# A change to a kernel

A Trainium2 kernel in raw Bass. Each change is traced through the code before it is run; then its result is given, and at the end why.

## The inputs

From the reference program:

~~~python
kernel_name = 'mk_conv_seq_d4_conv_nchw256_r4_854a8d'
~~~

The reference program's inputs, by name, type and shape:

~~~text
x: float32 [8, 64, 32, 32]
L0_conv_ln1_scale: float32 [64]
L0_conv_ln1_bias: float32 [64]
L0_conv_w_qkv: float32 [64, 192]
L0_conv_b_qkv: float32 [192]
L0_conv_w_proj: float32 [64, 64]
L0_conv_b_proj: float32 [64]
L0_conv_rel_bias_table: float32 [225, 8]
L0_conv_ln2_scale: float32 [64]
L0_conv_ln2_bias: float32 [64]
L0_conv_w_mlp1: float32 [64, 256]
L0_conv_b_mlp1: float32 [256]
L0_conv_w_mlp2: float32 [256, 64]
L0_conv_b_mlp2: float32 [64]
L1_conv_bias: float32 [64]
L1_conv_up_filter: float32 [12, 12]
L1_conv_down_filter: float32 [12, 12]
L2_conv_W_in: float32 [8, 32]
L2_conv_W_x: float32 [16, 33]
L2_conv_W_dt: float32 [1, 16]
L2_conv_b_dt: float32 [16]
L2_conv_A_logs: float32 [16, 16]
L2_conv_Ds: float32 [16]
L2_conv_W_out: float32 [16, 8]
L2_conv_gn_w: float32 [64]
L2_conv_gn_b: float32 [64]
L3_conv_ln_w: float32 [64]
L3_conv_ln_b: float32 [64]
L3_conv_skip_scale: float32 [1]
L3_conv_proj_w: float32 [64, 64]
L3_conv_proj_b: float32 [64]
L3_conv_in_w: float32 [64, 16]
L3_conv_conv_w: float32 [32, 1, 4]
L3_conv_conv_b: float32 [32]
L3_conv_xproj_w: float32 [36, 32]
L3_conv_dt_w: float32 [32, 4]
L3_conv_dt_b: float32 [32]
L3_conv_A_log: float32 [32, 16]
L3_conv_Dp: float32 [32]
L3_conv_out_w: float32 [16, 32]
L3_conv_fc1_w: float32 [256, 64]
L3_conv_fc1_b: float32 [256]
L3_conv_fc2_w: float32 [64, 256]
L3_conv_fc2_b: float32 [64]
~~~

## The kernel

This version passes the check below. Parts that the changes do not touch are left out, as marked.

~~~python
from contextlib import ExitStack
import numpy as np
import concourse.bass as bass
from concourse import mybir
F32 = mybir.dt.float32
F32R = mybir.dt.float32r
ALU = mybir.AluOpType
ACT = mybir.ActivationFunctionType
AX = mybir.AxisListType
ds = bass.ds
B, C, H, W = 8, 64, 32, 32
P = 128
# ... lines 13 to 15 left out
COLS = BL * HW
N = 512
CHUNKS = COLS // N
WS = 8
HEADS = 8
HD = C // HEADS
WIN = WS * WS
# ... lines 23 to 40 left out
TOK = 8
# ... lines 42 to 49 left out
def wait(eng, sem, value):
    if isinstance(value, int) and value <= 0:
        return
    eng.wait_ge(sem, value)
def live(p, n):
    return not isinstance(p, int) or 0 <= p < n
# ... lines 56 to 125 left out
    sel = np.zeros((P, 16, P), np.float32)
    seln = np.zeros((P, 8, P), np.float32)
    ysel = np.zeros((P, 4, 32), np.float32)
# ... lines 129 to 145 left out
    inw, xp, cw = i["L3_conv_in_w"], i["L3_conv_xproj_w"], i["L3_conv_conv_w"]
# ... lines 147 to 178 left out
class Scope:
    def __init__(self, nc, ctx):
        self.nc, self.ctx = nc, ctx
    def sb(self, name, shape, dt=F32):
        return self.ctx.enter_context(self.nc.sbuf_tensor(name, shape, dt))
    def banks(self, name, n, shape=(P, N), dt=F32):
        return [self.ctx.enter_context(self.nc.psum_tensor(f"{name}{k}", list(shape), dt)) for k in range(n)]
    def sem(self, name):
        return self.nc.alloc_semaphore(name=name)
def fetch(nc, ctx, dram, groups, tag=""):
# ... lines 189 to 192 left out
        def _(sp):
            for group in groups:
                at, width = layout(CONST[group])
                t, loaded = m.sb(f"k_{group}{tag}", [P, width]), m.sem(f"k_{group}{tag}_in")
                sp.dma_start(t[:], dram["pack_" + group]).then_inc(loaded, 16)
                found[group] = {name: t[:, lo:hi] for name, (lo, hi) in at.items()}, loaded
    return found
def layernorm(nc, consts, tag, src, dst, scale_name, bias_name, arrived=None):
    with ExitStack() as ctx:
        m = Scope(nc, ctx)
        c, const_in = consts["ln"]
# ... lines 204 to 208 left out
        block = ctx.enter_context(nc.Block())
        @block.tensor
        def _(pe):
            pe.wait_ge(const_in, 16)
            for n in range(CHUNKS + 2):
                if n < CHUNKS:
                    if arrived is not None:
                        pe.wait_ge(arrived[n * N // HW], 16 * HALVES)
                    wait(pe, norm_done, n - DEEP + 1)
                    pe.matmul(center[n % DEEP][:], c["center"], src[:, n * N:(n + 1) * N], start=True,
                              stop=True).then_inc(centered, 1)
                if n >= 2:
                    k = n - 2
                    pe.wait_ge(squared, k + 1)
                    wait(pe, logged, k - DEEP + 1)
                    pe.matmul(var[k % DEEP][:], c["mean"], square[:, k % DEEP], start=True,
                              stop=True).then_inc(var_done, 1)
        @block.scalar
        def _(act):
            act.preload_act_table_set("natural_log_exp_and_others")
            for n in range(CHUNKS + 2):
                if n < CHUNKS:
                    act.wait_ge(centered, n + 1)
                    wait(act, var_done, n - DEEP + 1)
                    act.activation(square[:, n % DEEP], center[n % DEEP][:], ACT.Square).then_inc(squared, 1)
                if n >= 2:
                    k = n - 2
                    act.wait_ge(var_done, k + 1)
                    act.activation(lnv[:, k % 2], var[k % DEEP][:], ACT.Ln, bias=LN_EPS).then_inc(logged, 1)
                    act.wait_ge(logged, k + 1)
                    wait(act, norm_done, k - DEEP + 1)
                    act.activation(rstd[:, k % DEEP], lnv[:, k % 2], ACT.Exp, scale=-0.5).then_inc(rstd_done, 1)
        @block.vector
        def _(dve):
            dve.wait_ge(const_in, 16)
            for n in range(CHUNKS):
                dve.wait_ge(rstd_done, n + 1)
                dve.wait_ge(squared, n + 1)
                dve.tensor_tensor(normed[:, n % 2], center[n % DEEP][:], rstd[:, n % DEEP],
                                  ALU.mult).then_inc(norm_done, 1)
                dve.wait_ge(norm_done, n + 1)
                dve.tensor_scalar(dst[:, n * N:(n + 1) * N], normed[:, n % 2], c[scale_name], c[bias_name],
                                  ALU.mult, ALU.add).then_inc(out_done, 1)
# ... lines 252 to 256 left out
def mlp(nc, consts, tag, group, src, resid, dst, out=None):
    with ExitStack() as ctx:
        m = Scope(nc, ctx)
        c, const_in = consts[group]
        hidden, act_out, total = m.banks(tag + "hid", 4), m.sb(tag + "gelu", [P, 2, 4, N]), m.banks(tag + "tot", 2)
        bias = m.sb(tag + "bias", [P, 1])
# ... lines 263 to 266 left out
        block = ctx.enter_context(nc.Block())
        @block.sync
        def _(sp):
            if out is not None:
                for n in range(CHUNKS):
                    sp.wait_ge(res_done, n + 1)
                    bl, at = n * N // HW, n * N % HW
                    for h in range(HALVES):
                        sp.dma_start(out[h * BL + bl, :, at:at + N],
                                     dst[h * C:(h + 1) * C, n * N:(n + 1) * N]).then_inc(stored, 16)
                sp.wait_ge(stored, 16 * HALVES * CHUNKS)
        @block.tensor
        def _(pe):
# ... lines 280 to 300 left out
        def _(act):
            act.wait_ge(const_in, 16)
            act.activation(w1[:, 0], c["w1"], ACT.Copy).then_inc(w1_hi, 1)
            def high(n):
                wait(act, hid_done, 4 * (n - 1))
                for h in range(HALVES):
                    split(act, src[:, n * N:(n + 1) * N], parts[:, n % 2, h], h, False).then_inc(hi_done, 1)
            high(0)
            for n in range(CHUNKS):
                if n + 1 < CHUNKS:
                    high(n + 1)
                wait(act, tot_done, n - 1)
                for unit in range(4):
                    k = unit % 2
                    act.wait_ge(hid_done, 4 * n + unit + 1)
                    act.activation(act_out[:, n % 2, unit], hidden[unit][:], ACT.Gelu,
                                   bias=c["b1"][:, k:k + 1]).then_inc(gelu_done, 1)
        @block.vector
        def _(dve):
# ... lines 320 to 338 left out
def attention(nc, consts, dram, xn, x):
    with ExitStack() as ctx:
        m = Scope(nc, ctx)
        c, const_in = consts["attn"]
        rel = m.sb("relrow", [P, WIN, HEADS])
        bias = m.sb("relbias", [P, HEADS, WIN])
# ... lines 345 to 356 left out
        rel_in, bias_done, zeroed = (m.sem("a_" + x) for x in ("rel", "bias", "zeroed"))
# ... lines 358 to 362 left out
        LAG_V, LAG_K, LAG_S, LAG_E, LAG_T, LAG_TO, LAG_O, LAG_N, LAG_Y = 3, 3, 4, 5, 6, 6, 7, 8, 9
        UN, PEEL = 8, 16
        block = ctx.enter_context(nc.Block())
# ... lines 366 to 368 left out
        def _(sp):
            for half in range(HALVES):
                for ny in range(WS):
                    at = half * WIN + ny * WS
                    src = dram["rel"][0:1, 0:1]
                    src = bass.AP(src.tensor, ny * REL * HEADS, [[HEADS, WS], [REL * HEADS, WS], [1, WS * HEADS]])
                    sp.dma_start(rel[at:at + WS].rearrange("p (a b) h -> p a (b h)", a=WS), src).then_inc(rel_in, 16)
        @block.scalar
        def _(act):
# ... lines 378 to 407 left out
        def _(pe):
# ... lines 409 to 479 left out
        def _(dve):
# ... lines 481 to 485 left out
            def body(s, u):
# ... lines 487 to 528 left out
                if (u - LAG_Y) % R == R - 1 and live(p, PAIRS):
                    dve.wait_ge(y_done, p + 1)
                    cols = ds((p + 1 - R) * WIN, ROWCOLS)
                    dve.scalar_tensor_tensor(out=x[:, cols], in0=ps_y[:, 0:ROWCOLS], scalar=c["bp"], in1=x[:, cols],
                                             op0=ALU.add, op1=ALU.add).then_inc(x_done, R)
            skewed(dve, PAIRS, UN, PEEL, body)
        @block.gpsimd
        def _(pool):
            pool.memset(qs[:], 0.0).then_inc(zeroed, 1)
            pool.wait_ge(const_in, 16)
            def body(s, u):
                p = s - LAG_K
                if live(p, PAIRS):
# ... lines 542 to 544 left out
                    pool.tensor_tensor(keys[:, b],
                                       ks[:, par, None, w * WIN:(w + 1) * WIN].to_broadcast([P, HEADS, WIN]),
                                       c["kmask"][:, :, None].to_broadcast([P, HEADS, WIN]),
                                       ALU.mult).then_inc(keys_done, 1)
                p = s - LAG_S
                if live(p, PAIRS):
                    b = (u - LAG_S) % 2
                    pool.wait_ge(top_done, p + 1)
# ... lines 553 to 562 stand in the diff
        lin, rect, act_y = (m.sb(t, [P, 2, N]) for t in ("lin", "rect", "acty"))
        act_parts = m.sb("actparts", [P, 3, 2, N], F32R)
        tile_out, tile_tok = m.sb("tileout", [P, 2, N]), m.sb("tiletok", [P, 2, N])
        ps_up, ps_down, ps_t = m.banks("psup", 3), m.banks("psdown", 3), m.banks("pstr", 2)
        band_hi, band_lo, tp_done, pos_hi, tp_out, act_hi = (
# ... lines 568 to 573 stand in the diff
        block = ctx.enter_context(nc.Block())
        @block.tensor
        def _(pe):
            pe.wait_ge(const_in, 16)
# ... lines 578 to 584 left out
            def product(bank, way, k, parts, first, last):
                for n, (of_band, of_data) in enumerate(((0, 0), (0, 1), (1, 0))):
                    mm = pe.matmul(bank[:], band_parts[:, way, of_band, k * P:(k + 1) * P], parts[:, of_data],
                                   start=(first and n == 0), stop=(last and n == 2))
# ... lines 589 to 603 left out
            def back(t):
# ... lines 605 to 628 left out
        def _(act):
# ... lines 630 to 666 left out
        def _(dve):
            def put(t):
                dve.wait_ge(back_done, t + 1)
                dve.tensor_copy(x.rearrange("p (b t n) -> p t b n", b=BL, n=P)[:, t],
                                ps_t[0][:].rearrange("p (b n) -> p b n", b=BL)).then_inc(x_done, 1)
            for t in range(TILES):
                dve.wait_ge(pos_hi, t + 1)
                dve.tensor_tensor(pos[:, t, 1], ps_t[t % 2][:], pos[:, t, 0].bitcast(F32),
                                  ALU.subtract).then_inc(tp_out, 1)
            def low(j):
                dve.wait_ge(act_hi, j + 1)
                wait(dve, acc_done, j - 2)
                dve.tensor_tensor(act_parts[:, j % 3, 1], act_y[:, j % 2], act_parts[:, j % 3, 0].bitcast(F32),
                                  ALU.subtract).then_inc(act_done, 1)
            for j in range(UPB):
                dve.wait_ge(lin_done, j + 1)
                dve.scalar_tensor_tensor(out=rect[:, j % 2], in0=lin[:, j % 2], scalar=SLOPE, in1=lin[:, j % 2],
                                         op0=ALU.mult, op1=ALU.max).then_inc(rect_done, 1)
                dve.wait_ge(rect_done, j + 1)
                wait(dve, act_done, j - 1)
                dve.tensor_scalar(act_y[:, j % 2], rect[:, j % 2], CLAMP, -CLAMP, ALU.min,
# ... lines 688 to 693 stand in the diff
            low(UPB - 1)
            for t in range((UPB - 1 - KM - LAG - 2) // BLK + 1, TILES):
                put(t)
        @block.gpsimd
        def _(pool):
            for way in range(2):
                pool.wait_ge(band_hi, way + 1)
                pool.tensor_tensor(band_parts[:, way, 1], bands[way], band_parts[:, way, 0].bitcast(F32),
# ... lines 702 to 719 stand in the diff
    def on_vector(dve):
        dve.tensor_scalar(low[:], c["alog"], AMAX, None, ALU.min).then_inc(low_done, 1)
        dve.wait_ge(grown_done, 1)
        dve.tensor_scalar(neg[:], grown[:], -1.0, None, ALU.mult).then_inc(neg_done, 1)
    def on_scalar(act):
        act.wait_ge(low_done, 1)
        act.activation(grown[:], low[:], ACT.Exp).then_inc(grown_done, 1)
        act.wait_ge(neg_done, 1)
    return neg, on_vector, on_scalar
UNITS = 128
UNROLL2, PEEL2 = 16, 16
def skewed2(eng, body):
    for s in range(PEEL2):
        body(s, s)
    with eng.Fori(0, (UNITS - PEEL2) // UNROLL2) as r:
        for u in range(UNROLL2):
            body(r * UNROLL2 + (PEEL2 + u), u)
    for s in range(UNITS, UNITS + PEEL2):
        body(s, s % UNROLL2)
def scan2(nc, consts, x, xt, y, selr, ysel):
    with ExitStack() as ctx:
        m = Scope(nc, ctx)
        c, const_in = consts["l2"]
        NPX, PX = 2 * N // TOK, N // TOK
        wdt, bdt2, wskip = m.sb("s_wdtb", [P, P]), m.sb("s_bdt2", [P, 1]), m.sb("s_wskip", [P, HALVES, P])
        xp = m.sb("s_xp", [P, N])
        delta, du = m.sb("s_delta", [P, N]), m.sb("s_du", [P, N])
        ex, one, ln = (m.sb("s_" + t, [P, N]) for t in ("ex", "one", "ln"))
        negid = m.sb("s_negid", [P, P], F32R)
        parts_b, parts_c, parts_d, parts_u = (m.sb("s_parts" + t, [P, 2, 2, N], F32R) for t in "bcdu")
        fore, aft = m.sb("s_fore", [P, 2, NPX, TOK]), m.sb("s_aft", [P, 2, NPX, TOK])
        ahead, back = (m.sb("s_" + t, [P, 4, 2 * N]) for t in ("ahead", "back"))
        prod = m.sb("s_prod", [P, 2, 2 * N])
        bs, cs = m.sb("s_bs", [P, 2, 2, N]), m.sb("s_cs", [P, 4, 2, N])
        ps_d, ps_u, feed = (m.banks("s_p" + t, 1, (P, 2 * N))[0] for t in ("d", "u", "feed"))
        ps_m, ps_y = (m.banks("s_p" + t, 1)[0] for t in "my")
        ready, zeroed = (m.sem("s_" + t) for t in ("ready", "zeroed"))
        xp_ps, xp_done, dt_ps, b_ps, c_ps, away_done, relu_done, ex_done, one_done, ln_done, grown_done, off_done, \
            log_done, delta_done, du_done, b_rest, c_rest = (m.sem("s_" + t) for t in (
                "xpps", "xpd", "dtps", "bps", "cps", "awayd", "relud", "exd", "oned", "lnd", "grownd", "offd",
                "logd", "deltad", "dud", "brest", "crest"))
        hi_d, hi_u, hi_b, hi_c, lo_d, lo_u, lo_b, lo_c = (
            m.sem("s_" + t) for t in ("hid", "hiu", "hib", "hic", "lod", "lou", "lob", "loc"))
        d_ps, fore_done, aft_done, u_rep, fed, ahead_done, back_done, prod_done, b_rep, b_copied, c_rep, \
# ... lines 764 to 769 stand in the diff
        block = ctx.enter_context(nc.Block())
        def place(u):
            u %= UNROLL2
# ... lines 773 to 779 stand in the diff
                        rows = slice(image // 4 * 64, image // 4 * 64 + 64)
                        mm = pe.matmul(bank, selr[rows, sel * P:(sel + 1) * P], parts[rows, part], start=(part == 0),
                                       stop=(part == 1), tile_position=(image // 4 * 64, 0))
                return mm
            def body(s, u):
                k, par, gi = u % 8, u // 8, s - u % 8
                p, v = s - LAG_D, u - LAG_D
                if live(p, UNITS):
                    half, j, g = place(v)
                    if v % 8 == 0:
                        pe.wait_ge(lo_u, p + 8)
                    wait(pe, fed, p)
                    spread((ps_u[:, 0:N], ps_u[:, N:2 * N]), (2 * j + g, 2 * j + 8 + g), (j, j + 4),
                           parts_u[:, half]).then_inc(u_rep, 1)
                if k in (3, 4) and live(s, UNITS):
# ... lines 795 to 797 left out
                if live(p, UNITS):
                    if v % 8 == 0:
                        pe.wait_ge(lo_d, p + 8)
                    wait(pe, fore_done, p)
                    wait(pe, aft_done, p)
                    spread((ps_d[:, 0:N], ps_d[:, N:2 * N]), (2 * j + g, 2 * j + 8 + g), (j, j + 4),
                           parts_d[:, half]).then_inc(d_ps, 1)
                q, w = s - LAG_B, u - LAG_B
                def states(i):
# ... lines 807 to 809 left out
                    if i == 1:
                        pe.wait_ge((b_copied, c_copied)[second], q - second + 1)
                    else:
                        if isinstance(q, int) and q == 0:
                            pe.wait_ge(lo_c, 8)
                        if 1 <= k <= 4 and live(s, UNITS):
                            pe.wait_ge((xp_done, relu_done, lo_b, lo_c)[k - 1], gi + 8)
                        if second:
                            pe.wait_ge(b_copied, q + 1)
                        else:
                            wait(pe, c_copied, q)
                    image = j + 4 * i
                    for part in range(2):
                        mm = pe.matmul(ps_m[:], selr[:, (16 + image) * P:(17 + image) * P],
                                       (parts_b, parts_c)[second][:, half, part], start=(part == 0), stop=(part == 1))
                    mm.then_inc((b_rep, c_rep)[second], 1)
                if live(q, UNITS):
                    states(0)
                o = s - LAG_Y
                if live(o, UNITS):
                    _, j, g = place(u - LAG_Y)
                    if (u - LAG_Y) % 8 == 0:
                        wait(pe, y_done, o)
                        off = 8 * o if isinstance(o, int) else o * 8
                        for h in range(HALVES):
# ... lines 835 to 841 stand in the diff
                            mm = pe.matmul(ps_y[quad * 32:(quad + 1) * 32].rearrange(
                                               "p (b h n) -> p h b n", h=HALVES, n=PX)[:, j % 2, j // 2::2],
                                           ysel[:, (2 * odd + g) * 32:(2 * odd + g + 1) * 32],
                                           terms[:, 2 * quad + odd], start=False, stop=(odd == 1 and g == 1),
                                           tile_position=(0, quad * 32), skip_group_check=True)
                    mm.then_inc(y_part, 1)
                if live(q, UNITS):
                    states(1)
                if k < 4 and live(s, UNITS):
                    if live(q, UNITS):
                        if w % 2:
                            pe.wait_ge(c_copied, q + 1)
                        else:
                            pe.wait_ge(b_copied, q + 2)
                    if k == 0:
# ... lines 857 to 862 stand in the diff
                        pe.wait_ge(relu_done, gi + 8)
                        pe.matmul(ps_m[:], c["wb"], xp[:], start=True, stop=True).then_inc(b_ps, 8)
                    if k == 3:
                        pe.wait_ge(lo_b, gi + 8)
                        pe.matmul(ps_m[:], c["wc"], xp[:], start=True, stop=True).then_inc(c_ps, 8)
            skewed2(pe, body)
        @block.scalar
# ... lines 870 to 878 stand in the diff
                    off = (o - 7) * 8
                    act.activation(y[:].rearrange("p h (b n) -> p b h n", n=HW)[:, :, :, ds(off, PX)],
                                   ps_y[:].rearrange("p (b h n) -> p b h n", h=HALVES, n=PX),
                                   ACT.Copy).then_inc(y_done, 8)
                p, v = s - LAG_D, u - LAG_D
                q, w = s - LAG_B, u - LAG_B
                rates = ps_d[:].rearrange("p (n t) -> p n t", t=TOK)
                def states(i):
                    second, buf = w % 2, w % (4 + 4 * (w % 2)) // 2
                    if live(q, UNITS):
                        act.wait_ge((b_rep, c_rep)[second], q - second + i + 1)
                        if second:
                            wait(act, prod_done, q - 7)
                        else:
                            wait(act, fed, q - 2)
                        act.activation((bs, cs)[second][:, buf, i], ps_m[:],
                                       ACT.Copy).then_inc((b_copied, c_copied)[second], 1)
                if k in (3, 4) and live(s, UNITS):
                    act.wait_ge((b_rest, c_rest)[k - 3], gi + 8)
                    act.activation((parts_b, parts_c)[k - 3][:, par, 1], ps_m[:],
                                   ACT.Copy).then_inc((lo_b, lo_c)[k - 3], 8)
                if live(p, UNITS):
                    b, g = v % 2, place(v)[2]
                    act.wait_ge(d_ps, p + 1)
                    wait(act, ahead_done, p - 1)
                    act.activation(fore[:, b, :, 1:], rates[:, :, 1:], ACT.Exp,
                                   scale=aneg[:, g:g + 1]).then_inc(fore_done, 1)
                states(0)
                if live(p, UNITS):
# ... lines 908 to 913 stand in the diff
                if k == 0:
                    act.wait_ge(xp_ps, gi + 8)
                    wait(act, c_ps, gi)
                    wait(act, du_done, gi)
                    act.activation(xp[:].rearrange("p (n t) -> p n t", t=TOK),
                                   ps_m[:].rearrange("p (t n) -> p n t", t=TOK), ACT.Copy).then_inc(xp_done, 8)
                if k == 1:
                    act.wait_ge(dt_ps, gi + 8)
                    wait(act, delta_done, gi)
                    act.activation(ex[:], ps_m[:], ACT.Abs, bias=bdt2[:, 0:1]).then_inc(away_done, 8)
                    wait(act, du_done, gi)
                    wait(act, hi_d, gi)
                    wait(act, lo_d, gi)
# ... lines 927 to 954 stand in the diff
            dve.wait_ge(const_in, 16)
            dve.tensor_scalar(wdt[:], c["wdt"], c["wx0"], None, ALU.mult).then_inc(ready, 1)
            dve.tensor_scalar(bdt2[:], c["bdt"], 2.0, None, ALU.mult).then_inc(ready, 1)
            for h in range(HALVES):
                dve.scalar_tensor_tensor(out=wskip[:, h], in0=c["wxp"][:, h * P:(h + 1) * P], scalar=2.0,
                                         in1=c["dskrow"], op0=ALU.mult, op1=ALU.mult).then_inc(ready, 1)
            dve.tensor_copy(negid[:], c["negid"]).then_inc(ready, 1)
            a_on_vector(dve)
            dve.wait_ge(zeroed, 2)
            def body(s, u):
                p, v = s - LAG_A, u - LAG_A
                if live(p, UNITS):
                    b, buf = v % 2, v % 4 // 2
                    dve.wait_ge(u_rep, p + 1)
                    if v % 2 == 0:
                        dve.wait_ge(b_copied, p + 2)
                    wait(dve, back_done, p)
                    dve.tensor_tensor(feed[:], ps_u[:], bs[:, buf].rearrange("p i n -> p (i n)"),
                                      ALU.mult).then_inc(fed, 1)
                if live(p, UNITS):
                    f, a = fore[:, b].rearrange("p n t -> p (n t)"), aft[:, b].rearrange("p n t -> p (n t)")
                    dve.wait_ge(fed, p + 1)
                    dve.wait_ge(fore_done, p + 1)
                    wait(dve, prod_done, p - 3)
                    dve.tensor_tensor_scan(ahead[:, v % 4], f, feed[:], 0.0, ALU.mult, ALU.add).then_inc(ahead_done, 1)
                    dve.wait_ge(aft_done, p + 1)
# ... lines 981 to 999 stand in the diff
                    wait(pool, y_part, p - 1)
# ... lines 1001 to 1009 stand in the diff
                    pool.wait_ge(ln_done, gi + 8)
                    pool.tensor_tensor(ex[:], ln[:], ex[:], ALU.add).then_inc(log_done, 8)
# ... lines 1012 to 1029 stand in the diff
                                       ALU.subtract).then_inc(lo_u, 8)
            skewed2(pool, body)
def gated(nc, consts, tag, group, src, y, func, dst, sums=None):
    with ExitStack() as ctx:
        m = Scope(nc, ctx)
        c, const_in = consts[group]
        gate, gated_y = m.sb(tag + "gate", [P, 2, N]), m.sb(tag + "gy", [P, 2, HALVES, N])
        ps_z, ps_o = m.banks(tag + "psz", 3), m.banks(tag + "pso", 2)
        z_done, gate_done, gy_done, o_done, dst_done = (
            m.sem(tag + t) for t in ("zd", "gated", "gyd", "od", "dstd"))
        block = ctx.enter_context(nc.Block())
        units = [(n, h) for n in range(CHUNKS) for h in range(HALVES)]
        @block.tensor
        def _(pe):
            pe.wait_ge(const_in, 16)
            for k in range(len(units) + 2):
                if k < len(units):
                    n, h = units[k]
                    wait(pe, gate_done, k - 2)
                    pe.matmul(ps_z[k % 3][:], c["wz"][:, h * P:(h + 1) * P], src[:, n * N:(n + 1) * N], start=True,
                              stop=True).then_inc(z_done, 1)
                if k >= 2 and k % 2 == 1:
                    n = k // 2 - 1
                    pe.wait_ge(gy_done, k - 1)
                    wait(pe, dst_done, n - 1)
                    for h in range(HALVES):
                        mm = pe.matmul(ps_o[n % 2][h * C:(h + 1) * C], c["wo"], gated_y[:, n % 2, h], start=True,
                                       stop=True, tile_position=(0, h * C))
                    mm.then_inc(o_done, 1)
        @block.scalar
        def _(act):
            for k in range(len(units)):
                act.wait_ge(z_done, k + 1)
                wait(act, gy_done, k - 1)
                act.activation(gate[:, k % 2], ps_z[k % 3][:], func).then_inc(gate_done, 1)
        @block.vector
        def _(dve):
# ... lines 1067 to 1084 left out
def groupnorm(nc, consts, src, sums, x):
    with ExitStack() as ctx:
        m = Scope(nc, ctx)
        c, const_in = consts["l2post"]
# ... lines 1089 to 1096 left out
        block = ctx.enter_context(nc.Block())
        @block.tensor
        def _(pe):
            pe.wait_ge(const_in, 16)
            pe.wait_ge(total_done, 1)
            pe.matmul(ps_m[:], c["gavg"], total[:], start=True, stop=True).then_inc(mean_ps, 1)
            pe.wait_ge(square_done, BL)
            pe.matmul(ps_v[:], c["gavg"], square[:], start=True, stop=True).then_inc(var_ps, 1)
        @block.scalar
        def _(act):
            act.preload_act_table_set("natural_log_exp_and_others")
            act.wait_ge(mean_done, 1)
            for bl in range(BL):
                wait(act, square_done, bl)
                act.activation(spread[:], src[:, bl * HW:(bl + 1) * HW], ACT.Square, bias=means[:, bl:bl + 1],
                               accum_out=square[:, bl:bl + 1]).then_inc(square_done, 1)
            act.wait_ge(var_ps, 1)
            act.activation(lnv[:], ps_v[:], ACT.Ln, scale=1.0 / HW, bias=LN_EPS).then_inc(logged, 1)
            act.wait_ge(logged, 1)
            act.activation(rstd[:], lnv[:], ACT.Exp, scale=-0.5).then_inc(rstd_done, 1)
            act.wait_ge(gain_done, 1)
            act.wait_ge(offset_done, 1)
            for bl in range(BL):
                wait(act, x_done, bl - 1)
                act.activation(scaled[:, bl % 2], src[:, bl * HW:(bl + 1) * HW], ACT.Identity,
                               scale=gain[:, bl:bl + 1], bias=offset[:, bl:bl + 1]).then_inc(scaled_done, 1)
        @block.vector
        def _(dve):
# ... lines 1125 to 1140 left out
def convolve3(nc, consts, xn, xc):
    with ExitStack() as ctx:
        m = Scope(nc, ctx)
        c, const_in = consts["l3conv"]
# ... lines 1145 to 1148 left out
        folded_done, w_hi, w_lo, zeroed, hi_done, lo_done, conv_done, silu_done = (
            m.sem("c_" + t) for t in ("foldedd", "whi", "wlo", "zeroed", "hi", "lo", "convd", "silud"))
        block = ctx.enter_context(nc.Block())
# ... lines 1152 to 1155 left out
        def _(pe):
            pe.wait_ge(w_lo, 1)
            pe.wait_ge(zeroed, 1)
            for u, (n, h) in enumerate(units):
                bl, at = place(n)
                wait(pe, silu_done, u - 3)
                pe.wait_ge(lo_done, u + 1)
                for back in range(taps):
                    for part in range(2):
                        mm = pe.matmul(banks[u % 4][:], w[:, part, taps - 1 - back],
                                       parts[:, h, bl, at - back:at - back + N], start=(back == 0 and part == 0),
                                       stop=(back == taps - 1 and part == 1))
                mm.then_inc(conv_done, 1)
        @block.scalar
        def _(act):
            def high(n):
                bl, at = place(n)
                for h in range(HALVES):
                    split(act, xn[:, n * N:(n + 1) * N], parts[:, h, bl, at:at + N], h, False).then_inc(hi_done, 1)
            act.wait_ge(folded_done, taps)
            act.activation(w[:, 0], folded[:], ACT.Copy).then_inc(w_hi, 1)
            high(0)
            for u, (n, h) in enumerate(units):
                if h == 0 and n + 1 < CHUNKS:
                    high(n + 1)
                act.wait_ge(conv_done, u + 1)
                act.activation(xc[:, h, n * N:(n + 1) * N], banks[u % 4][:], ACT.Silu,
                               bias=c["convb"]).then_inc(silu_done, 1)
        @block.vector
        def _(dve):
            dve.wait_ge(const_in, 16)
            for k in range(taps):
                dve.tensor_tensor(folded[:, k], c["wxi"], c["convw"][:, k * P:(k + 1) * P],
                                  ALU.mult).then_inc(folded_done, 1)
            dve.memset(parts[:, :, :, 0:taps].bitcast(F32), 0.0).then_inc(zeroed, 1)
            dve.wait_ge(w_hi, 1)
            dve.tensor_tensor(w[:, 1], folded[:], w[:, 0].bitcast(F32), ALU.subtract).then_inc(w_lo, 1)
            for u, (n, h) in enumerate(units):
                bl, at = place(n)
                dve.wait_ge(hi_done, u + 1)
                split(dve, xn[:, n * N:(n + 1) * N], parts[:, h, bl, at:at + N], h, True).then_inc(lo_done, 1)
def project3(nc, consts, src, x, out, resid):
    with ExitStack() as ctx:
        m = Scope(nc, ctx)
        c, const_in = consts["l3post"]
        banks = m.banks("j_ps", 3)
        proj_done, out_done, resid_done = (m.sem("j_" + t) for t in ("projd", "outd", "residd"))
        block = ctx.enter_context(nc.Block())
        @block.tensor
        def _(pe):
            pe.wait_ge(const_in, 16)
            for n in range(CHUNKS):
                wait(pe, out_done, n - 2)
                pe.matmul(banks[n % 3][:], c["wpj"], src[:, n * N:(n + 1) * N], start=True,
                          stop=True).then_inc(proj_done, 1)
        @block.vector
        def _(dve):
            dve.wait_ge(const_in, 16)
            for n in range(CHUNKS):
                cols = slice(n * N, (n + 1) * N)
                dve.wait_ge(proj_done, n + 1)
                dve.scalar_tensor_tensor(out=out[:, cols], in0=banks[n % 3][:], scalar=c["pjb"], in1=x[:, cols],
                                         op0=ALU.add, op1=ALU.add).then_inc(out_done, 1)
        @block.gpsimd
        def _(pool):
            for n in range(CHUNKS):
                cols = slice(n * N, (n + 1) * N)
                pool.wait_ge(out_done, n + 1)
                pool.tensor_tensor(resid[:, cols], out[:, cols], x[:, cols], ALU.add).then_inc(resid_done, 1)
def scan3(nc, consts, xc, selr, ysel):
    with ExitStack() as ctx:
        m = Scope(nc, ctx)
        c, const_in = consts["l3"]
        wdt = m.sb("r_wdtb", [P, P])
        delta, du, grown = m.sb("r_delta", [P, N]), m.sb("r_du", [P, N]), m.sb("r_grown", [P, N])
        relu, ex, one, ln, bcf = (m.sb("r_" + t, [P, N]) for t in ("relu", "ex", "one", "ln", "bcf"))
        parts = m.sb("r_parts", [P, 2, 3, 2, N], F32R)
        decay = m.sb("r_decay", [P, 2, Q4, N])
        state, prod = m.sb("r_state", [P, 2, Q4, N]), m.sb("r_prod", [P, 2, Q4, N])
        carry = m.sb("r_carry", [P, Q4, Q4])
        bs, cs = m.sb("r_bs", [P, 2, Q4, N]), m.sb("r_cs", [P, 2, Q4, N])
# ... lines 1237 to 1239 left out
        dt_ps, bc_ps, away_done, relu_done, ex_done, one_done, ln_done, grown_done, off_done, log_done, delta_done, \
            du_done, bcf_done = (m.sem("r_" + t) for t in (
                "dtps", "bcps", "awayd", "relud", "exd", "oned", "lnd", "grownd", "offd", "logd", "deltad", "dud",
                "bcfd"))
        hi_d, hi_u, hi_bc, lo_d, lo_u, lo_bc = (m.sem("r_" + t) for t in ("hid", "hiu", "hibc", "lod", "lou", "lobc"))
        d_ps, decayed, u_rep, fed, scanned, multiplied, b_rep, c_rep, b_copied, c_copied, carried, y_part, y_done = (
# ... lines 1246 to 1248 left out
        LAG_B, LAG_D, LAG_U, LAG_Y = 2, 5, 6, 7
        DT, DU, BC = range(3)
        block = ctx.enter_context(nc.Block())
# ... lines 1252 to 1256 left out
        def _(pe):
# ... lines 1258 to 1327 left out
        def _(act):
# ... lines 1329 to 1393 left out
        def _(dve):
            dve.wait_ge(const_in, 16)
            a_on_vector(dve)
            def body(s, u):
                p, v = s - LAG_U, u - LAG_U
                if live(p, STEPS):
# ... lines 1400 to 1406 left out
                    def scan(q):
# ... lines 1408 to 1436 left out
        def _(pool):
# ... lines 1438 to 1481 left out
def load(nc, m, dram, x):
    arrived = [m.sem(f"x_in{bl}") for bl in range(BL)]
    with nc.Block() as block:
        @block.sync
        def _(sp):
            for bl in range(BL):
                for h in range(HALVES):
                    sp.dma_start(x[h * C:(h + 1) * C, bl * HW:(bl + 1) * HW],
                                 dram["x"][h * BL + bl]).then_inc(arrived[bl], 16)
    return arrived
def program(nc, dram, out):
    with ExitStack() as kept:
        m = Scope(nc, kept)
        x, y = m.sb("x_act", [P, COLS]), m.sb("y_inner", [P, HALVES, COLS])
        selr, ysel = m.sb("selr", [P, 24 * P], F32R), m.sb("ysel", [P, 4 * 32])
        arrived = load(nc, m, dram, x)
        with ExitStack() as scan_consts:
            consts = fetch(nc, scan_consts, dram, ["l2"])
            xt = Scope(nc, scan_consts).sb("x_tokens", [P, COLS])
            with ExitStack() as first_consts:
                consts |= fetch(nc, first_consts, dram, ["ln", "attn", "mlp0", "scan", "fir"])
                with nc.cleanup_on_exit(), ExitStack() as layer:
                    xn = Scope(nc, layer).sb("x_norm0", [P, COLS])
                    layernorm(nc, consts, "n1", x, xn, "ln1_scale", "ln1_bias", arrived)
                    attention(nc, consts, dram, xn, x)
# ... lines 1507 to 1514 stand in the diff
        with ExitStack() as scan_consts:
            consts = fetch(nc, scan_consts, dram, ["l3"])
            with ExitStack() as first_consts:
                consts |= fetch(nc, first_consts, dram, ["l2post", "ln", "l3conv"], "3")
                with nc.cleanup_on_exit(), ExitStack() as layer:
                    mem = Scope(nc, layer)
# ... lines 1521 to 1525 left out
            scan3(nc, consts, y[:].rearrange("p h n -> p (h n)"), selr, ysel)
        mixed = m.sb("mixed3", [P, COLS])
        consts = fetch(nc, kept, dram, ["l3post", "ln", "mlp3"], "4")
# ... lines 1529 to 1551 left out
~~~

## The check

Each version is built for the chip and then run in the instruction-level simulator with its race detector on. The run must end, and the outputs must be finite and agree with the reference within bounds. A version can fail by a data race, a semaphore race, a deadlock, NaN or inf, wrong values, a read of memory that it has not written, or a refusal by the build. The simulator fills memory that was never written with NaN and refuses most reads of bytes that still belong to an earlier tile.

## Change 1, to the kernel above

~~~diff
--- before.py
+++ after.py
@@ -553,10 +553,11 @@
                     pool.tensor_tensor(logit[:, b], logit[:, b], top[:, b, :, None].to_broadcast([P, HEADS, WIN]),
                                        ALU.subtract).then_inc(shifted, 1)
             skewed(pool, PAIRS, UN, PEEL, body)
-def antialiased(nc, consts, x, xt):
+def antialiased(nc, consts, x, xt, selr, ysel):
     with ExitStack() as ctx:
         m = Scope(nc, ctx)
         c, const_in = consts["fir"]
+        scan, scan_in = consts["scan"]
         bands = c["up"], c["down"]
         band_parts = m.sb("bandparts", [P, 2, 2, KM * P], F32R)
         pos = m.sb("pos", [P, TILES, 2, N], F32R)
@@ -568,6 +569,7 @@
             m.sem("f_" + t) for t in ("bandhi", "bandlo", "tp", "poshi", "tpout", "acthi"))
         up_done, lin_done, rect_done, clamped, act_done, acc_done, tile_done, back_done, x_done, tok_done, xt_done, split_done = (
             m.sem("f_" + t) for t in ("up", "lin", "rect", "clamped", "act", "acc", "tile", "back", "x", "tok", "xt", "split"))
+        copied = m.sem("f_copied")
         LAG = 3
         def sources(j):
             return [(t, j - BLK * t) for t in range(TILES) if 0 <= j - BLK * t < KM]
@@ -688,6 +690,15 @@
                                   ALU.max).then_inc(clamped, 1)
                 if j >= 1:
                     low(j - 1)
+                if j == 8:
+                    dve.wait_ge(scan_in, 16)
+                    dve.tensor_copy(selr[:, 0:8 * P], scan["sel"][:, 0:8 * P]).then_inc(copied, 1)
+                if j == 10:
+                    dve.tensor_copy(selr[:, 8 * P:16 * P], scan["sel"][:, 8 * P:16 * P]).then_inc(copied, 1)
+                if j == 12:
+                    dve.tensor_copy(selr[:, 16 * P:], scan["seln"]).then_inc(copied, 1)
+                if j == 14:
+                    dve.tensor_copy(ysel[:], scan["ysel"]).then_inc(copied, 1)
                 t, rest = divmod(j - KM - LAG - 2, BLK)
                 if rest == 0 and t >= 0:
                     put(t)
@@ -702,18 +713,6 @@
                                    ALU.subtract).then_inc(band_lo, 1)
 STEPS = 64
 UNROLL, PEEL = 8, 8
-def selectors(nc, consts, selr, ysel):
-    with ExitStack() as ctx:
-        m = Scope(nc, ctx)
-        c, const_in = consts["scan"]
-        copied = m.sem("z_copied")
-        block = ctx.enter_context(nc.Block())
-        @block.vector
-        def _(dve):
-            dve.wait_ge(const_in, 16)
-            dve.tensor_copy(selr[:, 0:16 * P], c["sel"]).then_inc(copied, 1)
-            dve.tensor_copy(selr[:, 16 * P:], c["seln"]).then_inc(copied, 1)
-            dve.tensor_copy(ysel[:], c["ysel"]).then_inc(copied, 1)
 def prepare_a(m, tag, c, blocks_of_a):
     low, grown, neg = (m.sb(tag + t, [P, blocks_of_a]) for t in ("alow", "agrown", "aneg"))
     low_done, grown_done, neg_done = (m.sem(tag + t) for t in ("alowd", "agrownd", "anegd"))
@@ -764,6 +763,7 @@
             c_copied, y_part, y_done = (m.sem("s_" + t) for t in (
                 "dps", "fored", "aftd", "urep", "fed", "aheadd", "backd", "prodd", "brepd", "bcop",
                 "crepd", "ccop", "ypart", "ydone"))
+        last_sum, last_done = m.sem("s_lasts"), m.sem("s_lastd")
         summed = [m.sem("s_summed" + t) for t in "01"]
         aneg, a_on_vector, a_on_scalar = prepare_a(m, "s_", c, 2)
         LAG_B, LAG_D, LAG_A, LAG_S, LAG_P, LAG_Y, LAG_E = 7, 8, 9, 10, 12, 13, 14
@@ -773,7 +773,7 @@
             return u // 8, (0, 2, 1, 3)[u % 8 // 2], u % 2
         @block.tensor
         def _(pe):
-            pe.wait_ge(ready, 5)
+            pe.wait_ge(const_in, 16)
             def spread(banks, sels, images, parts):
                 for part in range(2):
                     for bank, sel, image in zip(banks, sels, images):
@@ -835,7 +835,10 @@
                             px = x[:].rearrange("p (b n) -> p b n", n=HW)[:, :, ds(off, PX)]
                             pe.matmul(ps_y[:].rearrange("p (b h n) -> p h b n", h=HALVES, n=PX)[:, h], wskip[:, h], px,
                                       start=(h == 0), stop=False, skip_group_check=True)
-                    pe.wait_ge(prod_done, o + 1)
+                    if isinstance(o, int) and o == UNITS - 1:
+                        pe.wait_ge(last_done, 1)
+                    else:
+                        pe.wait_ge(prod_done, o + 1)
                     terms = prod[:, (u - LAG_Y) % 2].rearrange("p (n t) -> p t n", t=TOK)
                     for odd in range(2):
                         for quad in range(4):
@@ -857,6 +860,8 @@
                         pe.matmul(ps_m[:], c["wxp"][:, par * P:(par + 1) * P], xt[:, ds((s - u) * 32, N)],
                                   start=True, stop=True).then_inc(xp_ps, 8)
                     if k == 1:
+                        if isinstance(s, int) and s == 1:
+                            pe.wait_ge(ready, 5)
                         pe.wait_ge(xp_done, gi + 8)
                         pe.matmul(ps_m[:], wdt[:], xp[:], start=True, stop=True).then_inc(dt_ps, 8)
                     if k == 2:
@@ -870,9 +875,21 @@
         def _(act):
             act.preload_act_table_set("natural_log_exp_and_others")
             a_on_scalar(act)
-            act.wait_ge(zeroed, 2)
             def body(s, u):
                 k, par, gi = u % 8, u // 8, s - u % 8
+                first = isinstance(s, int) and s < 8
+                def increment():
+                    act.wait_ge(ex_done, gi + 8)
+                    act.activation(one[:], ex[:], ACT.Copy, bias=1.0).then_inc(one_done, 8)
+                def logarithm():
+                    act.wait_ge(one_done, gi + 8)
+                    act.activation(ln[:], one[:], ACT.Ln).then_inc(ln_done, 8)
+                    act.wait_ge(ln_done, gi + 8)
+                    act.activation(one[:], one[:], ACT.Copy, bias=-1.0).then_inc(grown_done, 8)
+                def high_u():
+                    act.wait_ge(du_done, gi + 8)
+                    wait(act, u_rep, gi - 8)
+                    act.activation(parts_u[:, par, 0], du[:], ACT.Copy).then_inc(hi_u, 8)
                 o = s - LAG_E
                 if (u - LAG_E) % 8 == 7 and live(o, UNITS):
                     act.wait_ge(y_part, o + 1)
@@ -908,6 +925,8 @@
                     wait(act, back_done, p - 1)
                     act.activation(aft[:, b, :, :TOK - 1], rates[:, :, :TOK - 1], ACT.Exp,
                                    scale=aneg[:, g:g + 1]).then_inc(aft_done, 1)
+                if isinstance(s, int) and s == 7:
+                    high_u()
                 states(1)
                 if not live(s, UNITS):
                     return
@@ -927,28 +946,27 @@
                     act.activation(delta[:], ps_m[:], ACT.Relu, bias=bdt2[:, 0:1]).then_inc(relu_done, 8)
                     act.wait_ge(away_done, gi + 8)
                     act.activation(ex[:], ex[:], ACT.Exp, scale=-1.0).then_inc(ex_done, 8)
+                if k == 1 and first:
+                    increment()
+                    logarithm()
                 if k == 2:
                     act.wait_ge(b_ps, gi + 8)
                     wait(act, b_rep, gi - 8)
                     act.activation(parts_b[:, par, 0], ps_m[:], ACT.Copy).then_inc(hi_b, 8)
-                    act.wait_ge(ex_done, gi + 8)
-                    act.activation(one[:], ex[:], ACT.Copy, bias=1.0).then_inc(one_done, 8)
+                    if not first:
+                        increment()
                 if k == 3:
                     act.wait_ge(c_ps, gi + 8)
                     wait(act, c_rep, gi - 8)
                     act.activation(parts_c[:, par, 0], ps_m[:], ACT.Copy).then_inc(hi_c, 8)
-                    act.wait_ge(one_done, gi + 8)
-                    act.activation(ln[:], one[:], ACT.Ln).then_inc(ln_done, 8)
-                    act.wait_ge(ln_done, gi + 8)
-                    act.activation(one[:], one[:], ACT.Copy, bias=-1.0).then_inc(grown_done, 8)
+                    if not first:
+                        logarithm()
                 if k == 5:
                     act.wait_ge(delta_done, gi + 8)
                     wait(act, d_ps, gi - 8)
                     act.activation(parts_d[:, par, 0], delta[:], ACT.Copy).then_inc(hi_d, 8)
-                if k == 6:
-                    act.wait_ge(du_done, gi + 8)
-                    wait(act, u_rep, gi - 8)
-                    act.activation(parts_u[:, par, 0], du[:], ACT.Copy).then_inc(hi_u, 8)
+                if k == 6 and not first:
+                    high_u()
             skewed2(act, body)
         @block.vector
         def _(dve):
@@ -981,19 +999,52 @@
                     wait(dve, summed[b], 8 * (p - b) - 16)
                     dve.tensor_tensor_scan(back[:, v % 4, ::-1], a[:, ::-1], feed[:, ::-1], 0.0, ALU.mult,
                                            ALU.add).then_inc(back_done, 1)
+                if isinstance(p, int) and p == UNITS - 1:
+                    dve.wait_ge(ahead_done, UNITS)
+                    dve.wait_ge(back_done, UNITS)
+                    dve.tensor_tensor(ahead[:, v % 4], ahead[:, v % 4], back[:, v % 4], ALU.add).then_inc(last_sum, 1)
+                    dve.wait_ge(last_sum, 1)
+                    dve.wait_ge(c_copied, UNITS)
+                    dve.wait_ge(y_part, UNITS - 2)
+                    dve.tensor_tensor(prod[:, 1], ahead[:, v % 4], cs[:, v % 8 // 2].rearrange("p i n -> p (i n)"),
+                                      ALU.mult).then_inc(last_done, 1)
+                if not (isinstance(s, int) and s < 8):
+                    return
+                if s == 4:
+                    dve.wait_ge(grown_done, 8)
+                    dve.tensor_tensor(ex[:], ex[:], one[:], ALU.subtract).then_inc(off_done, 8)
+                    dve.wait_ge(off_done, 8)
+                    dve.wait_ge(ln_done, 8)
+                    dve.tensor_tensor(ex[:], ln[:], ex[:], ALU.add).then_inc(log_done, 8)
+                    dve.wait_ge(log_done, 8)
+                    dve.wait_ge(relu_done, 8)
+                    dve.tensor_tensor(delta[:], delta[:], ex[:], ALU.add).then_inc(delta_done, 8)
+                if s == 5:
+                    dve.wait_ge(delta_done, 8)
+                    dve.wait_ge(xp_done, 8)
+                    dve.tensor_tensor(du[:], delta[:], xp[:], ALU.mult).then_inc(du_done, 8)
+                if s == 6:
+                    dve.wait_ge(hi_d, 8)
+                    dve.tensor_tensor(parts_d[:, 0, 1], delta[:], parts_d[:, 0, 0].bitcast(F32),
+                                      ALU.subtract).then_inc(lo_d, 8)
+                if s == 7:
+                    dve.wait_ge(hi_u, 8)
+                    dve.tensor_tensor(parts_u[:, 0, 1], du[:], parts_u[:, 0, 0].bitcast(F32),
+                                      ALU.subtract).then_inc(lo_u, 8)
             skewed2(dve, body)
         @block.gpsimd
         def _(pool):
-            for t in (fore, aft):
-                pool.memset(t[:], 0.0).then_inc(zeroed, 1)
+            pool.memset(fore[:, :, :, 0:1], 0.0).then_inc(zeroed, 1)
+            pool.memset(aft[:, :, :, TOK - 1:TOK], 0.0).then_inc(zeroed, 1)
             def body(s, u):
                 k, par, gi = u % 8, u // 8, s - u % 8
+                first = isinstance(s, int) and s < 8
                 p, v = s - LAG_P, u - LAG_P
                 f, z = s - LAG_S, u - LAG_S
-                if live(f, UNITS):
+                if live(f, UNITS - 1):
                     pool.wait_ge(ahead_done, f + 1)
                     pool.wait_ge(back_done, f + 1)
-                if live(p, UNITS):
+                if live(p, UNITS - 1):
                     b, buf = v % 2, v % 8 // 2
                     if v % 2 == 0:
                         pool.wait_ge(c_copied, p + 2)
@@ -1001,9 +1052,9 @@
                     pool.wait_ge(summed[b], 8 * (p - b) + 16)
                     pool.tensor_tensor(prod[:, b], ahead[:, v % 4], cs[:, buf].rearrange("p i n -> p (i n)"),
                                        ALU.mult).then_inc(prod_done, 1)
-                if live(f, UNITS):
+                if live(f, UNITS - 1):
                     pool.dma_start(ahead[:, z % 4], back[:, z % 4], accum_op=ALU.add).then_inc(summed[z % 2], 16)
-                if k == 4 and live(s, UNITS):
+                if k == 4 and live(s, UNITS) and not first:
                     pool.wait_ge(grown_done, gi + 8)
                     pool.tensor_tensor(ex[:], ex[:], one[:], ALU.subtract).then_inc(off_done, 8)
                     pool.wait_ge(off_done, gi + 8)
@@ -1012,18 +1063,18 @@
                     pool.wait_ge(log_done, gi + 8)
                     pool.wait_ge(relu_done, gi + 8)
                     pool.tensor_tensor(delta[:], delta[:], ex[:], ALU.add).then_inc(delta_done, 8)
-                if k == 5 and live(s, UNITS):
+                if k == 5 and live(s, UNITS) and not first:
                     pool.wait_ge(delta_done, gi + 8)
                     pool.wait_ge(xp_done, gi + 8)
                     wait(pool, hi_u, gi)
                     wait(pool, lo_u, gi)
                     pool.tensor_tensor(du[:], delta[:], xp[:], ALU.mult).then_inc(du_done, 8)
-                if k == 6 and live(s, UNITS):
+                if k == 6 and live(s, UNITS) and not first:
                     pool.wait_ge(hi_d, gi + 8)
                     wait(pool, d_ps, gi - 8)
                     pool.tensor_tensor(parts_d[:, par, 1], delta[:], parts_d[:, par, 0].bitcast(F32),
                                        ALU.subtract).then_inc(lo_d, 8)
-                if k == 7 and live(s, UNITS):
+                if k == 7 and live(s, UNITS) and not first:
                     pool.wait_ge(hi_u, gi + 8)
                     wait(pool, u_rep, gi - 8)
                     pool.tensor_tensor(parts_u[:, par, 1], du[:], parts_u[:, par, 0].bitcast(F32),
@@ -1507,8 +1558,7 @@
                     layernorm(nc, consts, "n2", x, xn, "ln2_scale", "ln2_bias")
                     mlp(nc, consts, "m0", "mlp0", xn, x, x)
                 with nc.cleanup_on_exit():
-                    antialiased(nc, consts, x, xt)
-                    selectors(nc, consts, selr, ysel)
+                    antialiased(nc, consts, x, xt, selr, ysel)
             with nc.cleanup_on_exit():
                 scan2(nc, consts, x, xt, y, selr, ysel)
         xn = m.sb("x_norm3", [P, COLS])
~~~

### Trace

1. Hunks in order.
   - `antialiased` gains `selr, ysel`, reads `consts["scan"]`, and allocates `f_copied`.
   - Its DVE loop gains four copies, at j = 8, 10, 12, 14. `selectors` goes.
   - `scan2` allocates `last_sum` and `last_done`.
   - PE's opening wait becomes `const_in`, with `ready` 5 moved to s == 1.
   - PE's last y term waits on `last_done`.
   - ACT loses `zeroed`. For s < 8 it does `increment`/`logarithm` at k = 1 and `high_u` at s = 7.
   - DVE takes the first group's softplus, du, lo_d and lo_u, and also unit 127's sum and product.
   - Pool's memsets shrink to one column each. It skips group 0 and unit 127.
   - The caller changes to match.

2. Selector copies. Are the pieces complete? The old copy filled `selr[:, 0:16 * P]` from `sel`. The new ones cover 0:8P, 8P:16P and 16P:24P, plus `ysel`. Each is the same kind of DVE cast from F32 to F32R or F32 to F32 as before, SBUF to SBUF, and `dve.wait_ge(scan_in, 16)` precedes the first. The `scan` pack stays in the `first_consts` scope around the call. The j = 14 copy needs UPB of at least 15. UPB's line is left out, but `pos` is read through t = TILES-1, and the rearrange with n = P gives 1024/128 = 8 tiles. `sources` allows j up to 7*BLK + KM - 1, so BLK = 2 with any KM ≥ 1 reaches 14. BLK itself is not printed.

3. Nothing waits on `copied`. The removed block had no waiter either, so the handoff to PE rests on the block and `cleanup_on_exit` boundary, which still lies between `antialiased` and `scan2`. No printed line in `antialiased` reads `selr` or `ysel`. That boundary orders all engines in both versions.

4. PE's `ready` wait. Which matmul reads a prepared tensor before s = 1? At s = 0 only `c["wxp"]` with `xt` is multiplied, covered by `const_in` 16. `wdt` is read after `pe.wait_ge(ready, 5)` at s = 1, k = 1. The rest-terms at s = 3, 4 and `wskip` at s = 13 come later. ACT reads `bdt2` only after `act.wait_ge(dt_ps, gi + 8)`, which follows that PE wait. Ordered.

5. `zeroed` on ACT. Could ACT's `fore` write at s = 8 meet the memset? The columns are disjoint (0 against 1:, and TOK-1 against :TOK-1), and together they fill the tile, so no NaN remains. Besides, ACT waits `d_ps` 1. PE gives it after `lo_d` 8, which DVE issues after `dve.wait_ge(zeroed, 2)`. The order holds even for a coarse range check.

6. Group 0 on ACT. At s = 1: ex = Abs, then `away_done`, Exp, `ex_done` 8, one = ex+1, `one_done` 8, Ln, `ln_done` 8, one - 1, `grown_done` 8. Each step waits on the previous one. Nothing here needs a later engine step, and PE's k = 2 needs only `relu_done`.

7. Group 0 on DVE.
   - s = 4: `grown_done` 8, ex -= one; `off_done` 8 and `ln_done` 8, ex = ln + ex; `log_done` 8 and `relu_done` 8, delta += ex. Same-engine dependences have completion waits.
   - s = 5: `delta_done` 8 and `xp_done` 8, then du.
   - s = 6: `hi_d` 8 from ACT's s = 5.
   - s = 7: `hi_u` 8 from ACT's s = 7.
   The slices `parts_d[:, 0, 1]` and `parts_u[:, 0, 1]` match par = 0.

8. Does this start-up cycle? ACT s = 5 needs `delta_done` 8 (DVE s = 4). ACT s = 7 runs `states(0)` needing `b_rep` 1. PE's q = 0 gives that after `lo_c` 8 (ACT s = 4). Then `high_u` needs `du_done` 8 (DVE s = 5). PE s = 7 `states(1)` needs `b_copied` 1, already issued. PE s = 8 needs `lo_u` 8 and `lo_d` 8, which DVE gives at s = 7 and 6 with no scan in between (p < 0). No cycle.

9. Mixed incrementers. Could Pool's second increment overtake DVE's first?
   - Pool's s = 12 waits `grown_done` 16. ACT reaches that after s = 9, where `delta_done`, `du_done`, `hi_d` and `lo_d` at 8 are waited. So off, log, delta, du and lo_d all have DVE's 8 first.
   - `lo_u`: Pool waits `lo_u` 8 at s = 13 before du, ahead of its own increment at s = 15.
   The buffers ex, one and delta are freed by the same waits; xp by `c_ps` 8 and `du_done` 8 at s = 8; du by `hi_u`/`lo_u` 8.

10. A middle trip. At s = 20 inside the loop, s is an expression, so `first` is False and `not first` keeps Pool's path. ACT at k = 6 calls `high_u`, with the old `u_rep` wait. Same order as before.

11. Tail indices. p = 127 is s = 136, u = 8, v = -1: ahead and back slot 3, cs slot 7//2 = 3, prod slot 1. PE at s = 140 has u = 12, so `(u - LAG_Y) % 2` = 1. These agree.

12. Tail waits on DVE.
   - Slot reuse: `prod_done` 124 frees ahead slot 3 from p = 123. `summed[1]` needs 8*126-16 = 992 = 62 DMAs, and p = 123 is the 62nd odd unit.
   - The sum follows `ahead_done` and `back_done` 128, and `last_sum` 1 precedes the product.
   - `c_copied` reaches 64 pairs × 2 = 128.
   - prod slot 1 was last used by p = 125, whose read raises `y_part` to 126 = UNITS-2.

13. Does DVE's wait on `y_part` 126 stall something it needs? PE's o = 125 (s = 138) needs `prod_done` 126. Pool's p = 125 (s = 137) needs `summed[1]` 8*124+16 = 1008 = 63 DMAs, the last being f = 125 at s = 135. Pool s = 136 needs only ahead and back 127. ACT's q = 127 at s = 134 needs `prod_done` 120, and its last `fore`/`aft` at s = 135 need `ahead_done` and `back_done` 126. None of these waits on `last_done`, and DVE has no scans left after p = 127. It drains.

14. Pool's missing unit. `live(p, UNITS - 1)` ends products at 126, so `prod_done` ends at 127. Consumers ask at most 127 (PE, o = 126), 124 (DVE) and 120 (ACT). PE's o = 127 takes `last_done` 1, and ACT's final evacuation at s = 141 asks `y_part` 128, which PE raises at s = 140. Pool's last even product wants 8*126+16 = 1024 = 64 DMAs, for p = 0..126 even: exactly 64.

15. Operands. All new DVE inputs are SBUF F32 at partition 0 over 128 partitions. The Trainium skill's VectorE page warns only about inputs in different quadrants and same-engine reads without a wait; neither occurs. No SBUF tensor is added; three semaphores enter and one leaves.

16. Weighing: no fault was found. The riskiest new access is DVE's write of `prod[:, 1]` for unit 127, closed by `dve.wait_ge(y_part, UNITS - 2)`. The remaining doubt is in unprinted lines such as UPB. The forecast is a pass.

Verdict before the run: it passes the check (chance of passing: 88 in 100).

### Result

The version passed the check. It also gave the right result on a Trainium2 chip.

## Why change 1 passed

A near version failed with a semaphore race:

~~~text
SemaphoreRace: DVE (I-5985) increments semaphore 153:s_summed1 from 1008 to 1024 and is not ordered after Pool (I-6329)'s wait for it >= 1008, which can be met by Pool (I-6319) (incremented it to 1008) and also by this update: on hardware the wait may pass after either.
~~~

From that version to this one:

~~~diff
--- before.py
+++ after.py
@@ -764,5 +764,5 @@
                 "dps", "fored", "aftd", "urep", "fed", "aheadd", "backd", "prodd", "brepd", "bcop",
                 "crepd", "ccop", "ypart", "ydone"))
-        last_done = m.sem("s_lastd")
+        last_sum, last_done = m.sem("s_lasts"), m.sem("s_lastd")
         summed = [m.sem("s_summed" + t) for t in "01"]
         aneg, a_on_vector, a_on_scalar = prepare_a(m, "s_", c, 2)
@@ -1003,6 +1003,6 @@
                     dve.wait_ge(ahead_done, UNITS)
                     dve.wait_ge(back_done, UNITS)
-                    dve.tensor_tensor(ahead[:, v % 4], ahead[:, v % 4], back[:, v % 4], ALU.add).then_inc(summed[1], 16)
-                    dve.wait_ge(summed[1], 8 * UNITS)
+                    dve.tensor_tensor(ahead[:, v % 4], ahead[:, v % 4], back[:, v % 4], ALU.add).then_inc(last_sum, 1)
+                    dve.wait_ge(last_sum, 1)
                     dve.wait_ge(c_copied, UNITS)
                     dve.wait_ge(y_part, UNITS - 2)
~~~

The fragile place is unit 127, whose sum moves from Pool's accumulating DMA to DVE. Pool counts DMAs on `summed[b]`. Its product for p = 125 waits for `summed[1]` >= 8*124 + 16 = 1008, which is 63 odd-unit DMAs (1 to 125).

In the near version DVE's last add also raised `summed[1]` by 16. Of Pool's own progress, DVE's waits for unit 127 before that add ask only for `prod_done` 124 and `summed[1]` 992; the two scan counts at 128 are DVE's own. The `y_part` wait comes after the add. Nothing places the increment after Pool's wait for 1008, or after the DMA for unit 125 that this wait counts, so the message says the wait "can be met by" Pool's I-6319 and "also by this update". By count, 992 + 16 from DVE is already 1008 with the DMA for unit 125 not landed, so Pool could multiply a partial `ahead[:, 1]`. That outcome was not run.

Here the add does `.then_inc(last_sum, 1)` and DVE waits `last_sum` 1. Only Pool's DMAs raise `summed[1]`, ending at 1008. Rule, for the race in the message: an increment that could also meet a pending wait must be ordered after that wait or after the increments that the wait counts. The DMA page's warning about sharing a semaphore between DMAs in flight is the same arithmetic.

Product and slot: `dve.wait_ge(y_part, UNITS - 2)` is 126, so PE has read unit 125 from `prod[:, 1]`, and PE reads the new product only after `last_done` 1.

The trace in hindsight. The forecast was right. Steps 12 to 14 decided it: 992, 1008, 1024, 124, 126 and 127 all recount correctly. Two sentences say "only" too broadly, without harm to the verdict. Step 13 says that Pool's s = 136 needs only ahead and back 127, but the product for p = 124 is in the same step and waits for `c_copied` 126, `y_part` 123 and `summed[0]` 1008; none of these depends on `last_done`. Step 15 says that the VectorE page warns only about two things, but that page also warns, among others, about partly overlapping operands in the 2-port modes; the in-place add is a `tensor_tensor`, which has no such mode. The gap is that step 12 only notes that "`last_sum` 1 precedes the product". It never asks whether the add could share `summed[1]`, the fault of the near version; step 9 asks that question only for group 0. Step 2 rested on unprinted `BLK` and `UPB`. The correct result leaves no sign that a selector copy was skipped.

To carry over. When the last unit of a pipeline moves to another engine, check whether its completion raises a counter on which the old engine still has a pending wait. If the increment could also meet that wait, and nothing orders it after that wait or after the increments that the wait counts, give it its own semaphore.
